# First full kernel for the fused layernorm, novelty-gate and routed-FFN block, written for five hand-synchronised engines in a software pipeline over the batch

A Trainium2 kernel in raw Bass, reviewed for correctness before it was run.

## The reference

~~~python
import numpy as np
import jax
import jax.numpy as jnp
def _softmax(x, axis=-1):
    return jax.nn.softmax(x, axis=axis)
def _gelu(x):
    return jax.nn.gelu(x, approximate=True)
def _silu(x):
    return jax.nn.silu(x)
def _sigmoid(x):
    return jax.nn.sigmoid(x)
def _layernorm(x, axis=-1, eps=1e-05):
    m = jnp.mean(x, axis=axis, keepdims=True)
    v = jnp.var(x, axis=axis, keepdims=True)
    return (x - m) / jnp.sqrt(v + eps)
def _scatter_add(tgt, idx, src, axis=0):
    return tgt.at[idx].add(src)
def _segment_sum(src, seg, n):
    return jax.ops.segment_sum(src, seg, n)
kernel_name = 'mk_prb_d1_jaxref_r4_249968'
def setup_inputs(seed: int=0):
    np.random.seed(seed)
    _w = jnp.asarray
    def _L0_attn_setup():
        import math
        import jax, jax.numpy as jnp
        import numpy as np
        B, T, D = (8, 512, 256)
        def _gelu(x):
            c = math.sqrt(2.0 / math.pi)
            return 0.5 * x * (1.0 + jnp.tanh(c * (x + 0.044715 * x * x * x)))
        def _normalize(x, axis):
            n = jnp.linalg.norm(x, axis=axis, keepdims=True)
            return x / jnp.maximum(n, 1e-12)
        key = jax.random.key(seed)
        k1, k2 = jax.random.split(key)
        x = jax.random.normal(k1, (B, T, D), dtype=jnp.float32)
        ema_out = _normalize(jax.random.normal(k2, (D,), dtype=jnp.float32), 0)[..., 0] if False else None
        ema = jax.random.normal(k2, (D,), dtype=jnp.float32)
        ema = ema / jnp.maximum(jnp.linalg.norm(ema), 1e-12)
        return {'x': x, 'ema_out': ema, 'logit_decay': jnp.float32(math.log(0.9 / 0.1)), 'log_tau': jnp.float32(math.log(2.0)), 'log_blend': jnp.float32(math.log(0.3 / 0.7)), 'logit_blend_seq': jnp.float32(0.0)}
    _L0_attn_in = _L0_attn_setup()
    def _L0_ffn_setup():
        import jax, jax.numpy as jnp
        import numpy as np
        B, S, D = (4, 512, 256)
        P = 9
        DM = D // 4
        EPS = 1e-05
        def _mix(x, mix_kernel):
            xp = jnp.pad(x, ((0, 0), (1, 1), (0, 0)))
            return mix_kernel[0] * xp[:, :-2] + mix_kernel[1] * xp[:, 1:-1] + mix_kernel[2] * xp[:, 2:]
        def _layernorm(h, gamma, beta):
            mu = jnp.mean(h, axis=-1, keepdims=True)
            var = jnp.var(h, axis=-1, keepdims=True)
            return (h - mu) * jax.lax.rsqrt(var + EPS) * gamma + beta
        key = jax.random.key(seed)
        ks = jax.random.split(key, 12)
        sc_in = 1.0 / np.sqrt(D)
        sc_mid = 1.0 / np.sqrt(DM)
        return {'x': jax.random.normal(ks[0], (B, S, D), dtype=jnp.float32), 'mix_kernel': jax.random.normal(ks[1], (3, D), dtype=jnp.float32) * 0.5, 'W1': jax.random.normal(ks[2], (P, D, DM), dtype=jnp.float32) * sc_in, 'b1': jnp.zeros((P, DM), dtype=jnp.float32), 'W2': jax.random.normal(ks[3], (P, DM, D), dtype=jnp.float32) * sc_mid, 'b2': jnp.zeros((P, D), dtype=jnp.float32), 'Wo1': jax.random.normal(ks[4], (D, DM), dtype=jnp.float32) * sc_in, 'bo1': jnp.zeros((DM,), dtype=jnp.float32), 'Wo2': jax.random.normal(ks[5], (DM, P), dtype=jnp.float32) * sc_mid, 'bo2': jnp.zeros((P,), dtype=jnp.float32), 'gamma': jnp.ones((D,), dtype=jnp.float32), 'beta': jnp.zeros((D,), dtype=jnp.float32)}
    _L0_ffn_in = _L0_ffn_setup()
    _d = {'L0_attn_x': _L0_attn_in['x'], 'L0_attn_ema_out': _L0_attn_in['ema_out'], 'L0_attn_logit_decay': _L0_attn_in['logit_decay'], 'L0_attn_log_tau': _L0_attn_in['log_tau'], 'L0_attn_log_blend': _L0_attn_in['log_blend'], 'L0_attn_logit_blend_seq': _L0_attn_in['logit_blend_seq'], 'L0_ffn_mix_kernel': _L0_ffn_in['mix_kernel'], 'L0_ffn_W1': _L0_ffn_in['W1'], 'L0_ffn_b1': _L0_ffn_in['b1'], 'L0_ffn_W2': _L0_ffn_in['W2'], 'L0_ffn_b2': _L0_ffn_in['b2'], 'L0_ffn_Wo1': _L0_ffn_in['Wo1'], 'L0_ffn_bo1': _L0_ffn_in['bo1'], 'L0_ffn_Wo2': _L0_ffn_in['Wo2'], 'L0_ffn_bo2': _L0_ffn_in['bo2'], 'L0_ffn_gamma': _L0_ffn_in['gamma'], 'L0_ffn_beta': _L0_ffn_in['beta']}
    _x0 = _d['L0_attn_x']
    _d['L0_attn_x'] = jax.random.normal(jax.random.fold_in(jax.random.key(seed), 1), (4, 1024, 256), dtype=_x0.dtype)
    del _x0
    return _d
def reference(L0_attn_x, L0_attn_ema_out, L0_attn_logit_decay, L0_attn_log_tau, L0_attn_log_blend, L0_attn_logit_blend_seq, L0_ffn_mix_kernel, L0_ffn_W1, L0_ffn_b1, L0_ffn_W2, L0_ffn_b2, L0_ffn_Wo1, L0_ffn_bo1, L0_ffn_Wo2, L0_ffn_bo2, L0_ffn_gamma, L0_ffn_beta):
    def _L0_attn_ref(x, ema_out, logit_decay, log_tau, log_blend, logit_blend_seq):
        import math
        import jax, jax.numpy as jnp
        import numpy as np
        B, T, D = (8, 512, 256)
        def _gelu(x):
            c = math.sqrt(2.0 / math.pi)
            return 0.5 * x * (1.0 + jnp.tanh(c * (x + 0.044715 * x * x * x)))
        def _normalize(x, axis):
            n = jnp.linalg.norm(x, axis=axis, keepdims=True)
            return x / jnp.maximum(n, 1e-12)
        Bx, Tx, Dx = x.shape
        tau = jnp.exp(log_tau)
        alpha = jax.nn.sigmoid(log_blend)
        w_seq = jax.nn.sigmoid(logit_blend_seq)
        out = _gelu(x)
        out_norm = _normalize(out, -1)
        ema_norm = ema_out / jnp.maximum(jnp.linalg.norm(ema_out), 1e-12)
        ema_sim = jnp.einsum('btd,d->bt', out_norm, ema_norm)
        sim_mat = jnp.einsum('btd,bsd->bts', out_norm, out_norm)
        causal = jnp.tril(jnp.ones((Tx, Tx), dtype=bool), k=-1)
        sim_past = jnp.where(causal[None], sim_mat, -2.0)
        seq_sim = jnp.max(sim_past, axis=-1)
        has_past = (jnp.arange(Tx) > 0)[None, :]
        seq_sim = jnp.where(has_past, seq_sim, ema_sim)
        familiarity = w_seq * seq_sim + (1.0 - w_seq) * ema_sim
        novelty = jnp.exp(-tau * familiarity)
        gate = 1.0 - alpha + alpha * novelty
        return out * gate[..., None]
    def _L0_ffn_ref(x, mix_kernel, W1, b1, W2, b2, Wo1, bo1, Wo2, bo2, gamma, beta):
        import jax, jax.numpy as jnp
        import numpy as np
        B, S, D = (4, 512, 256)
        P = 9
        DM = D // 4
        EPS = 1e-05
        def _mix(x, mix_kernel):
            xp = jnp.pad(x, ((0, 0), (1, 1), (0, 0)))
            return mix_kernel[0] * xp[:, :-2] + mix_kernel[1] * xp[:, 1:-1] + mix_kernel[2] * xp[:, 2:]
        def _layernorm(h, gamma, beta):
            mu = jnp.mean(h, axis=-1, keepdims=True)
            var = jnp.var(h, axis=-1, keepdims=True)
            return (h - mu) * jax.lax.rsqrt(var + EPS) * gamma + beta
        x_mixed = _mix(x, mix_kernel)
        h = jnp.einsum('bsd,pdm->bspm', x_mixed, W1) + b1
        stacked_paths = jnp.einsum('bspm,pmd->bspd', h, W2) + b2
        scores = jnp.tanh(x_mixed @ Wo1 + bo1) @ Wo2 + bo2
        idx = jnp.argmax(scores, axis=-1)
        weights = jax.nn.one_hot(idx, P, dtype=stacked_paths.dtype)
        collapsed = jnp.einsum('bspd,bsp->bsd', stacked_paths, weights)
        return _layernorm(x + collapsed, gamma, beta)
    x = L0_attn_x
    xn = _layernorm(x, axis=-1)
    x = x + _L0_attn_ref(xn, L0_attn_ema_out, L0_attn_logit_decay, L0_attn_log_tau, L0_attn_log_blend, L0_attn_logit_blend_seq) + _L0_ffn_ref(xn, L0_ffn_mix_kernel, L0_ffn_W1, L0_ffn_b1, L0_ffn_W2, L0_ffn_b2, L0_ffn_Wo1, L0_ffn_bo1, L0_ffn_Wo2, L0_ffn_bo2, L0_ffn_gamma, L0_ffn_beta)
    return x
_drawn_inputs = setup_inputs
def setup_inputs(seed=0):
    import zlib
    import numpy as np
    out = dict(_drawn_inputs(seed))
    spreads = {'L0_ffn_b1': (0.0, 0.1),
     'L0_ffn_b2': (0.0, 0.1),
     'L0_ffn_bo1': (0.0, 0.1),
     'L0_ffn_bo2': (0.0, 0.1),
     'L0_ffn_gamma': (1.0, 0.2),
     'L0_ffn_beta': (0.0, 0.1)}
    factors = {}
    for name, (base, spread) in spreads.items():
        noise = np.random.default_rng([zlib.crc32(name.encode()), seed]).standard_normal(out[name].shape)
        drawn = base * np.exp(spread * noise) if base else spread * noise
        out[name] = jnp.asarray(drawn.astype(out[name].dtype))
    for name, factor in factors.items():
        out[name] = (out[name] * factor).astype(out[name].dtype)
    return out
~~~

## The kernel

A first version; none has passed the check yet.

The kernel keeps all four sequences in SBUF and overlaps the front end of sequence b+1 (layernorm, GELU, unit vectors, mixed tokens) with the similarity, gate and expert work of sequence b. Most operands that need near-fp32 accuracy are split into fp16 high and low parts, so for them the PE multiplies fp16 operands and accumulates in fp32. The argmax route becomes a one-hot mask, which the PE expands and which is applied to the hidden activations. Cross-engine hand-offs go through monotone semaphores, with starting credits on some of them standing in for the first trips.

~~~python
from contextlib import ExitStack
import concourse.bass as bass
from concourse import mybir
F32 = mybir.dt.float32
F16 = mybir.dt.float16
ALU = mybir.AluOpType
ACT = mybir.ActivationFunctionType
AX = mybir.AxisListType
RMAX = bass.bass_isa.ReduceOp.max
P = 128
LN_EPS = 1e-5
NORM_MIN = 1e-12
SCALE_MIN = 1e-4
NATURAL = 2.718281828459045
def build(nc, x, ema, log_tau, log_blend, logit_seq, mix_k, W1, b1, W2, b2, Wo1, bo1, Wo2, bo2,
          gamma, beta, out):
    B, T, D = x.shape
    E, _, M = W1.shape
    NT = T // P
    KD = D // P
    GT = 4
    NG = NT // GT
    GW = GT * P
    NJ = E // 2
    NH = NJ + 1
    EM = E * M
    PAD = 32
    CHUNKS = NG * KD
    PIECES = [(t, 0, min(t + 1, 4)) for t in range(4)]
    PIECES += [p for t in range(4, NT) for p in ((t, 0, 4), (t, 4, t + 1))]
    NP = len(PIECES)
    ctx = ExitStack()
    with ctx:
        def sb(name, shape, dt=F32):
            return ctx.enter_context(nc.sbuf_tensor(name, shape, dt))
        def ps(name, shape, dt=F32):
            return ctx.enter_context(nc.psum_tensor(name, shape, dt))
        def sem(name):
            return ctx.enter_context(nc.semaphore(name))
        ident = sb("ident", [P, P])
        ident16 = sb("ident16", [P, P], F16)
        future16 = sb("future16", [P, P], F16)
        prio = sb("prio", [P, GT, E])
        mhalf = sb("mhalf", [P, NT])
        e_base = sb("e_base", [P, NT])
        first_row = sb("first_row", [P, 1])
        not_first = sb("not_first", [P, 1])
        knobs = sb("knobs", [P, 3])
        tau = sb("tau", [P, 8])
        kmix = sb("kmix", [P, 3, KD])
        kabs = sb("kabs", [P, KD])
        ema_n = sb("ema_n", [P, 2])
        ema_col = sb("ema_col", [P, KD])
        ema_hl = sb("ema_hl", [P, KD, 2], F16)
        mixt = sb("mixt", [P, CHUNKS, GW])
        spare = mixt[:, :, :].rearrange("p c w -> p (c w)").rearrange("p (j d) -> p j d", d=D)
        w2s = spare[:, 0:NJ + 1, :]
        b2s = spare[:, NJ + 1, :]
        ema_row = spare[:, NJ + 2, :]
        ema_sq = spare[:, NJ + 3, :]
        z = sb("z", [P, NG, GT, D])
        w1s = z[:, :, :, :].rearrange("p g t d -> p (g t d)")[:, 0:KD * (EM + M)].rearrange("p (k c) -> p k c", k=KD)
        w1h = sb("w1h", [P, KD, EM + M], F16)
        w1l = sb("w1l", [P, KD, EM + M], F16)
        w2h = sb("w2h", [P, NJ + 1, D], F16)
        w2l = sb("w2l", [P, NJ, D], F16)
        b2h = sb("b2h", [P, D], F16)
        tailB = sb("tailB", [P, D], F16)
        b1s = sb("b1s", [P, NJ + 1])
        bo1s = sb("bo1s", [P, 1])
        wo2s = sb("wo2s", [P, E])
        bo2r = sb("bo2r", [P, E])
        gam = sb("gam", [P, D])
        bet = sb("bet", [P, D])
        amax = sb("amax", [P, 6])
        gmax = sb("gmax", [P, 6])
        sc = sb("sc", [P, 24])
        x_sb = sb("x_sb", [P, B, NT, D])
        out_sb = sb("out_sb", [P, B, NT, D])
        uT = sb("uT", [P, B, 2 * KD, T], F16)
        xmT = sb("xmT", [P, B, 2 * KD, T], F16)
        mv = sb("mv", [P, NT, 2])
        var_e = sb("var_e", [P, NT])
        rstd_s = sb("rstd_s", [P, NT])
        rstd = sb("rstd", [P, B, NT])
        nbias = sb("nbias", [P, NT])
        ss = sb("ss", [P, NT])
        ss_b = sb("ss_b", [P, NT])
        rnorm = sb("rnorm", [P, NT])
        expo = sb("expo", [P, NT])
        gate = sb("gate", [P, NT])
        stats = sb("stats", [P, NT, 6])
        xn_st = sb("xn_st", [P, 4, D])
        junk = sb("junk", [P, 2, D], F16)
        uh_st = sb("uh_st", [P, 2, D], F16)
        ul_st = sb("ul_st", [P, 2, D], F16)
        xnT = sb("xnT", [P, KD, T + 2])
        smax = sb("smax", [P, NT, 2])
        seq = sb("seq", [P, NT])
        ems = sb("ems", [P, NT])
        fix = sb("fix", [P, 1])
        novelty = sb("novelty", [P, NT])
        sT = sb("sT", [P, GW])
        sco = sb("sco", [P, GT, E])
        top = sb("top", [P, GT, 2])
        ohp = sb("ohp", [P, GT, PAD], F16)
        ohT = sb("ohT", [PAD, GW], F16)
        pick = sb("pick", [PAD, NH, P], F16)
        mask_sb = sb("mask_sb", [P, 2, GW], F16)
        hm = sb("hm", [P, 2, GW])
        hh = sb("hh", [P, NG, NJ, GW], F16)
        hl = sb("hl", [P, NG, NJ, GW], F16)
        tA = sb("tA", [P, NG, GW], F16)
        tB = sb("tB", [P, NG, GW], F16)
        rc = sb("rc", [P, NG, GT])
        zst = sb("zst", [P, GT, 6])
        zmv = sb("zmv", [P, NG, GT, 2])
        zve = sb("zve", [P, NG, GT])
        zr = sb("zr", [P, NG, GT])
        zb = sb("zb", [P, NG, GT])
        simP = [ps(f"simP{i}", [P, 512]) for i in range(2)]
        trP = ps("trP", [P, 512])
        trU = trP[:, 0:256].bitcast(F16).rearrange("p (c q) -> p c q", c=2 * KD)
        trX = trP[:, 256:512].rearrange("p (k q) -> p k q", k=KD)
        hP = [ps(f"hP{i}", [P, GW]) for i in range(2)]
        maskP = ps("maskP", [P, GW])
        yP = ps("yP", [P, D])
        miscP = ps("miscP", [P, 512])
        scoP = miscP[:, 0:GT * E].rearrange("p (i e) -> p i e", i=GT)
        emaP = miscP[:, 64:64 + 2 * NT].rearrange("p (t c) -> p t c", c=2)
        settled = sem("settled")
        w_loaded = sem("w_loaded")
        x_loaded = sem("x_loaded")
        pool_c = sem("pool_c")
        consts = sem("consts")
        amax_ready = sem("amax_ready")
        gmax_ready = sem("gmax_ready")
        knobs_in = sem("knobs_in")
        knobs_exp = sem("knobs_exp")
        ema_ss = sem("ema_ss")
        ema_rn = sem("ema_rn")
        dve_setup = sem("dve_setup")
        weights_ready = sem("weights_ready")
        st_ready = sem("st_ready")
        mv_ready = sem("mv_ready")
        var_ready = sem("var_ready")
        rstd_kept = sem("rstd_kept")
        rstd_ready = sem("rstd_ready")
        nb_ready = sem("nb_ready")
        xn_ready = sem("xn_ready")
        gelu_done = sem("gelu_done")
        tx_done = sem("tx_done")
        xe_done = sem("xe_done")
        ss_ready = sem("ss_ready")
        ss_bounded = sem("ss_bounded")
        rn_ready = sem("rn_ready")
        uh_ready = sem("uh_ready")
        ul_ready = sem("ul_ready")
        tu_done = sem("tu_done")
        ue_done = sem("ue_done")
        m0_done = sem("m0_done")
        m1_done = sem("m1_done")
        m2_done = sem("m2_done")
        xh_done = sem("xh_done")
        xl_done = sem("xl_done")
        sim_ready = sem("sim_ready")
        sim_free = sem("sim_free")
        ema_ready = sem("ema_ready")
        fam_c = sem("fam_c")
        expo_ready = sem("expo_ready")
        nov_ready = sem("nov_ready")
        gate_ready = sem("gate_ready")
        h_ready = sem("h_ready")
        tanh_done = sem("tanh_done")
        sco_ready = sem("sco_ready")
        arg_c = sem("arg_c")
        oh_ready = sem("oh_ready")
        ohTP_ready = sem("ohTP_ready")
        ohT_ready = sem("ohT_ready")
        maskP_ready = sem("maskP_ready")
        mask_ready = sem("mask_ready")
        hm_done = sem("hm_done")
        hi_done = sem("hi_done")
        lo_done = sem("lo_done")
        y_ready = sem("y_ready")
        z_done = sem("z_done")
        zs_c = sem("zs_c")
        zmv_ready = sem("zmv_ready")
        zve_ready = sem("zve_ready")
        zr_ready = sem("zr_ready")
        w_norm = sem("w_norm")
        zb_ready = sem("zb_ready")
        pool_g = sem("pool_g")
        w_affine = sem("w_affine")
        a_done = sem("a_done")
        o_ready = sem("o_ready")
        stored = sem("stored")
        def need(eng, s, v):
            if not isinstance(v, int) or v > 0:
                eng.wait_ge(s, v)
        loads = [
            (knobs[:, 0:1], log_tau.partition_broadcast(P)),
            (knobs[:, 1:2], log_blend.partition_broadcast(P)),
            (knobs[:, 2:3], logit_seq.partition_broadcast(P)),
            (ema_row[:, :], ema.partition_broadcast(P)),
            (bo2r[:, :], bo2.partition_broadcast(P)),
            (gam[:, :], gamma.partition_broadcast(P)),
            (bet[:, :], beta.partition_broadcast(P)),
            (wo2s[M:2 * M, :], Wo2),
            (bo1s[M:2 * M, :], bo1.rearrange("(m o) -> m o", o=1)),
            (b1s[:, 0:NJ], b1[0:2 * NJ, :].rearrange("(j a) m -> (a m) j", a=2)),
            (b1s[0:M, NJ:NJ + 1], b1[E - 1:E, :].rearrange("o m -> m o")),
            (w2s[:, 0:NJ, :], W2[0:2 * NJ].rearrange("(j a) m d -> (a m) j d", a=2)),
            (w2s[0:M, NJ, :], W2[E - 1]),
            (w2s[M:2 * M, NJ, :], W2[E - 1]),
            (b2s[M:M + E, :], b2),
            (b2s[M + PAD:M + PAD + E, :], b2),
            (ema_col[:, :], ema.rearrange("(k p) -> p k", p=P)),
        ]
        for k in range(KD):
            loads += [
                (w1s[:, k, 0:EM].rearrange("p (e m) -> p e m", e=E),
                 W1[:, k * P:(k + 1) * P, :].rearrange("e p m -> p e m")),
                (w1s[:, k, EM:EM + M], Wo1[k * P:(k + 1) * P, :]),
                (kmix[:, :, k], mix_k[:, k * P:(k + 1) * P].rearrange("j p -> p j")),
            ]
        def settle(eng):
            eng.sem_inc(settled, 1)
        block = ctx.enter_context(nc.Block())
        def schedule(eng, front_stats, sim, front_tile, front_norm, gates, ffn, front_unit, front_mix):
            def front(n):
                front_stats(n)
                for t in range(NT):
                    front_tile(n, t)
                front_norm(n)
                front_unit(n)
                front_mix(n)
            def batch(b, following):
                if following is not None:
                    front_stats(following)
                for t in range(NT):
                    sim(b, t)
                    if following is not None:
                        front_tile(following, t)
                if following is not None:
                    front_norm(following)
                gates(b)
                ffn(b, 0)
                if following is not None:
                    front_unit(following)
                ffn(b, 1)
                if following is not None:
                    front_mix(following)
            front(0)
            with eng.Fori(0, B - 1) as b:
                batch(b, b + 1)
            batch(B - 1, None)
        def nothing(*_):
            pass
        @block.sync
        def _(sp):
            xv = x.rearrange("b (t p) d -> b p t d", p=P)
            sp.dma_start(x_sb[:, 0], xv[0]).then_inc(x_loaded, 16)
            sp.wait_ge(consts, 1)
            for dst, src in loads:
                sp.dma_start(dst, src, allow_slow_non_contiguous=True).then_inc(w_loaded, 16)
            for n in range(1, B):
                sp.wait_ge(x_loaded, 16 * n)
                sp.dma_start(x_sb[:, n], xv[n]).then_inc(x_loaded, 16)
            ov = out.rearrange("b (g t p) d -> b g p t d", p=P, t=GT)
            def ffn(b, g):
                sp.wait_ge(o_ready, NG * b + g + 1)
                sp.dma_start(ov[b, g], out_sb[:, b, g * GT:(g + 1) * GT]).then_inc(stored, 16)
            schedule(sp, nothing, nothing, nothing, nothing, nothing, ffn, nothing, nothing)
            sp.wait_ge(stored, 16 * NG * B)
        @block.gpsimd
        def _(pool):
            count = [0]
            def link(ins):
                count[0] += 1
                ins.then_inc(pool_c, 1)
                pool.wait_ge(pool_c, count[0])
            nc.gpsimd.memset(b1s[:, :], 0.0)
            nc.gpsimd.memset(amax[:, :], 0.0)
            nc.gpsimd.memset(b2s[:, :], 0.0).then_inc(consts, 1)
            nc.gpsimd.memset(xnT[:, :, 0:1], 0.0)
            nc.gpsimd.memset(xnT[:, :, T + 1:T + 2], 0.0)
            nc.gpsimd.memset(ohp[:, :, :], 0.0)
            nc.gpsimd.memset(smax[:, :, :], -8.0)
            nc.gpsimd.memset(mhalf[:, :], -0.5)
            nc.gpsimd.memset(e_base[:, :], NATURAL)
            nc.gpsimd.memset(first_row[:, :], 0.0)
            nc.gpsimd.memset(not_first[:, :], 1.0)
            nc.gpsimd.memset(future16[:, :], 0.0)
            nc.gpsimd.memset(ident16[:, :], 0.0)
            nc.gpsimd.memset(pick[:, :, :], 0.0)
            nc.gpsimd.iota(prio[:, :, :], pattern=[[0, GT], [-1, E]], base=E, channel_multiplier=0,
                           allow_small_or_imprecise_dtypes=True)
            link(nc.gpsimd.memset(ident[:, :], 0.0))
            nc.gpsimd.affine_select(out=ident[:, :], in_=ident[:, :], compare_op=ALU.not_equal, fill=1.0,
                                    base=0, pattern=[[-1, P]], channel_multiplier=1)
            nc.gpsimd.affine_select(out=ident16[:, :], in_=ident16[:, :], compare_op=ALU.not_equal, fill=1.0,
                                    base=0, pattern=[[-1, P]], channel_multiplier=1)
            nc.gpsimd.affine_select(out=pick[:, 0, 0:M], in_=pick[:, 0, 0:M], compare_op=ALU.not_equal, fill=1.0,
                                    base=1 - E, pattern=[[0, M]], channel_multiplier=1)
            own = pick[:, 0, M:P].rearrange("e (r c) -> e r c", c=PAD)
            nc.gpsimd.affine_select(out=own, in_=own, compare_op=ALU.not_equal, fill=1.0,
                                    base=0, pattern=[[0, 2], [-1, PAD]], channel_multiplier=1)
            pairs = pick[:, 1:NH, :].rearrange("e q (a m) -> e q a m", a=2)
            nc.gpsimd.affine_select(out=pairs, in_=pairs, compare_op=ALU.not_equal, fill=1.0,
                                    base=0, pattern=[[-2, NJ], [-1, 2], [0, M]], channel_multiplier=1)
            nc.gpsimd.affine_select(out=future16[:, :], in_=future16[:, :], compare_op=ALU.is_gt, fill=-4.0,
                                    base=0, pattern=[[-1, P]], channel_multiplier=1)
            nc.gpsimd.affine_select(out=first_row[:, :], in_=first_row[:, :], compare_op=ALU.not_equal, fill=1.0,
                                    base=0, pattern=[[0, 1]], channel_multiplier=1)
            nc.gpsimd.affine_select(out=not_first[:, :], in_=not_first[:, :], compare_op=ALU.not_equal, fill=0.0,
                                    base=0, pattern=[[0, 1]], channel_multiplier=1).then_inc(consts, 1)
            setup_done = [False]
            def setup():
                pool.wait_ge(amax_ready, 1)
                nc.gpsimd.partition_all_reduce(gmax[:, :], amax[:, :], P, RMAX).then_inc(gmax_ready, 1)
                pool.wait_ge(knobs_in, 1)
                nc.gpsimd.tensor_tensor(knobs[:, :], e_base[:, 0:3], knobs[:, :], ALU.pow).then_inc(knobs_exp, 1)
                pool.wait_ge(ema_ss, 1)
                nc.gpsimd.tensor_tensor(ema_n[:, 1:2], ema_n[:, 0:1], mhalf[:, 0:1], ALU.pow).then_inc(ema_rn, 1)
            def front_stats(n):
                pool.wait_ge(var_ready, n + 1)
                nc.gpsimd.tensor_tensor(rstd_s[:, :], var_e[:, :], mhalf[:, :], ALU.pow).then_inc(rstd_ready, 1)
                if not setup_done[0]:
                    setup_done[0] = True
                    setup()
            def front_norm(n):
                pool.wait_ge(ss_bounded, n + 1)
                nc.gpsimd.tensor_tensor(rnorm[:, :], ss_b[:, :], mhalf[:, :], ALU.pow).then_inc(rn_ready, 1)
            def gates(b):
                pool.wait_ge(expo_ready, b + 2)
                nc.gpsimd.tensor_tensor(novelty[:, :], e_base[:, :], expo[:, :], ALU.pow).then_inc(nov_ready, 1)
            def ffn(b, g):
                G = NG * b + g
                for q in range(NH):
                    H = NH * G + q
                    s = (NH * g + q) % 2
                    pool.wait_ge(hi_done, H + 1)
                    if q == 0:
                        nc.gpsimd.tensor_tensor(tA[M:2 * M, g], hm[0:M, s], tA[0:M, g],
                                                ALU.subtract).then_inc(lo_done, 1)
                    else:
                        if q == 1:
                            pool.wait_ge(lo_done, H + 2)
                        nc.gpsimd.tensor_tensor(hl[:, g, q - 1], hm[:, s], hh[:, g, q - 1],
                                                ALU.subtract).then_inc(lo_done, 1)
                pool.wait_ge(zve_ready, G + 1)
                nc.gpsimd.tensor_tensor(zr[:, g], zve[:, g], mhalf[:, 0:GT], ALU.pow).then_inc(zr_ready, 1)
                for i in range(GT):
                    Y = GT * G + i
                    pool.wait_ge(w_norm, Y + 1)
                    nc.gpsimd.tensor_tensor(z[:, g, i], z[:, g, i], gam[:, :], ALU.mult).then_inc(pool_g, 1)
                    pool.wait_ge(pool_g, Y + 1)
                    nc.gpsimd.tensor_tensor(z[:, g, i], z[:, g, i], bet[:, :], ALU.add).then_inc(w_affine, 1)
            nc.gpsimd.sem_inc(lo_done, 2)
            schedule(pool, front_stats, nothing, nothing, front_norm, gates, ffn, nothing, nothing)
        @block.scalar
        def _(act):
            def front_tile(n, t):
                act.wait_ge(xn_ready, NT * n + t + 1)
                settle(act)
                nc.scalar.activation(out_sb[:, n, t], xn_st[:, t % 4], ACT.Gelu_apprx_tanh).then_inc(gelu_done, 1)
                act.wait_ge(tx_done, NT * n + t + 1)
                if t == 0:
                    need(act, m2_done, CHUNKS * n)
                nc.scalar.copy(xnT[:, :, 1 + t * P:1 + (t + 1) * P], trX[:, :, :]).then_inc(xe_done, 1)
            def front_norm(n):
                act.wait_ge(gelu_done, NT * n + NT)
                need(act, ss_ready, NT * n)
                for t in range(NT):
                    if t >= 2:
                        act.wait_ge(ss_ready, NT * n + t - 1)
                    settle(act)
                    nc.scalar.activation(junk[:, t % 2], out_sb[:, n, t], ACT.Square,
                                         accum_out=ss[:, t:t + 1]).then_inc(ss_ready, 1)
                need(act, tu_done, NT * n)
                act.wait_ge(rn_ready, n + 1)
            def front_unit(n):
                for t in range(NT):
                    if t >= 2:
                        act.wait_ge(tu_done, NT * n + t - 1)
                    settle(act)
                    nc.scalar.activation(uh_st[:, t % 2], out_sb[:, n, t], ACT.Copy,
                                         scale=rnorm[:, t:t + 1]).then_inc(uh_ready, 1)
            def front_mix(n):
                act.wait_ge(xe_done, NT * n + NT)
                act.wait_ge(weights_ready, 1)
                for c in range(CHUNKS):
                    h, k = divmod(c, KD)
                    need(act, xl_done, CHUNKS * (n - 1) + c + 1 if not isinstance(n, int) or n else 0)
                    nc.scalar.activation(mixt[:, c], xnT[:, k, h * GW:(h + 1) * GW], ACT.Copy,
                                         scale=kmix[:, 0, k:k + 1]).then_inc(m0_done, 1)
                for c in range(CHUNKS):
                    h, k = divmod(c, KD)
                    act.wait_ge(m2_done, CHUNKS * n + c + 1)
                    settle(act)
                    nc.scalar.copy(xmT[:, n, k, h * GW:(h + 1) * GW], mixt[:, c]).then_inc(xh_done, 1)
            def ffn(b, g):
                G = NG * b + g
                act.wait_ge(h_ready, NH * G + 1)
                nc.scalar.activation(sT[M:2 * M, :], hP[(NH * g) % 2][M:2 * M, :], ACT.Tanh,
                                     bias=bo1s[M:2 * M, :], scale=sc[M:2 * M, 8:9]).then_inc(tanh_done, 1)
                act.wait_ge(y_ready, GT * G + GT)
                def mask(q):
                    H = NH * G + q
                    act.wait_ge(maskP_ready, H + 1)
                    act.wait_ge(hm_done, H + 1)
                    s = (NH * g + q) % 2
                    if q == 0:
                        nc.scalar.copy(mask_sb[0:M, s], maskP[0:M, :])
                        nc.scalar.copy(tB[M:2 * M, g], maskP[M:2 * M, :]).then_inc(mask_ready, 1)
                    else:
                        nc.scalar.copy(mask_sb[:, s], maskP[:, :]).then_inc(mask_ready, 1)
                def high(q):
                    H = NH * G + q
                    s = (NH * g + q) % 2
                    act.wait_ge(hm_done, H + 3)
                    if q == 0:
                        nc.scalar.copy(tB[0:M, g], hm[0:M, s])
                        nc.scalar.copy(tA[0:M, g], hm[0:M, s]).then_inc(hi_done, 1)
                    else:
                        nc.scalar.copy(hh[:, g, q - 1], hm[:, s]).then_inc(hi_done, 1)
                act.wait_ge(ohTP_ready, G + 1)
                nc.scalar.copy(ohT[:, :], maskP[0:PAD, :]).then_inc(ohT_ready, 1)
                mask(0)
                for q in range(1, NH):
                    mask(q)
                    high(q - 1)
                high(NH - 1)
            nc.scalar.sem_inc(mask_ready, 1)
            schedule(act, nothing, nothing, front_tile, front_norm, nothing, ffn, front_unit, front_mix)
        @block.vector
        def _(dve):
            count = [0]
            def mark(ins):
                count[0] += 1
                ins.then_inc(dve_setup, 1)
            def link(ins):
                mark(ins)
                dve.wait_ge(dve_setup, count[0])
            ts = nc.vector.tensor_scalar
            stt = nc.vector.scalar_tensor_tensor
            def setup():
                dve.wait_ge(w_loaded, 16 * len(loads))
                dve.wait_ge(consts, 2)
                ts(knobs[:, 1:3], knobs[:, 1:3], -1.0, None, ALU.mult).then_inc(knobs_in, 1)
                mark(nc.vector.tensor_tensor(ema_sq[:, :], ema_row[:, :], ema_row[:, :], ALU.mult))
                link(nc.vector.tensor_reduce(kabs[:, :], kmix[:, :, :].rearrange("p j k -> p k j"), AX.X, ALU.add,
                                             apply_absolute_value=True))
                mark(nc.vector.reduce_sum(ema_n[:, 0:1], ema_sq[:, :], AX.X))
                nc.vector.reduce_max(amax[:, 0:1], kabs[:, :], AX.X)
                for col, src in ((1, w1s[:, :, 0:EM]), (2, w1s[:, :, EM:EM + M]), (3, w2s[:, :, :]),
                                 (4, b1s[:, :]), (5, b2s[:, :])):
                    last = nc.vector.tensor_reduce(amax[:, col:col + 1], src, AX.XY if len(src.shape) == 3 else AX.X, ALU.max,
                                                   apply_absolute_value=True)
                last.then_inc(amax_ready, 1)
                dve.wait_ge(dve_setup, count[0])
                ts(ema_n[:, 0:1], ema_n[:, 0:1], NORM_MIN * NORM_MIN, None, ALU.max).then_inc(ema_ss, 1)
                dve.wait_ge(knobs_exp, 1)
                link(ts(tau[:, 3:5], knobs[:, 1:3], 1.0, None, ALU.add))
                link(nc.vector.reciprocal(tau[:, 5:7], tau[:, 3:5]))
                nc.vector.tensor_copy(tau[:, 1:2], tau[:, 5:6])
                ts(tau[:, 2:3], tau[:, 5:6], -1.0, 1.0, ALU.mult, ALU.add)
                link(ts(tau[:, 7:8], knobs[:, 0:1], -1.0, None, ALU.mult))
                link(nc.vector.tensor_tensor(tau[:, 3:4], tau[:, 6:7], tau[:, 7:8], ALU.mult))
                link(nc.vector.tensor_tensor(tau[:, 4:5], tau[:, 7:8], tau[:, 3:4], ALU.subtract))
                dve.wait_ge(ema_rn, 1)
                link(ts(ema_col[:, :], ema_col[:, :], ema_n[:, 1:2], None, ALU.mult))
                link(nc.vector.tensor_copy(ema_hl[:, :, 0], ema_col[:, :]))
                nc.vector.tensor_tensor(ema_hl[:, :, 1], ema_col[:, :], ema_hl[:, :, 0], ALU.subtract)
                dve.wait_ge(gmax_ready, 1)
                def col(i):
                    return sc[:, i:i + 1]
                link(ts(col(0), gmax[:, 0:1], SCALE_MIN, None, ALU.max))
                link(nc.vector.reciprocal(col(1), col(0)))
                ts(kmix[:, :, :], kmix[:, :, :], col(1), None, ALU.mult)
                link(ts(col(2), gmax[:, 4:5], col(1), SCALE_MIN, ALU.mult, ALU.max))
                link(nc.vector.tensor_tensor(col(2), col(2), gmax[:, 1:2], ALU.max))
                link(nc.vector.reciprocal(col(3), col(2)))
                link(nc.vector.tensor_tensor(col(4), col(2), col(0), ALU.mult))
                link(nc.vector.reciprocal(col(5), col(4)))
                link(ts(col(6), gmax[:, 2:3], SCALE_MIN, None, ALU.max))
                link(nc.vector.reciprocal(col(7), col(6)))
                nc.vector.tensor_tensor(col(8), col(6), col(0), ALU.mult)
                link(ts(col(9), gmax[:, 5:6], col(5), SCALE_MIN, ALU.mult, ALU.max))
                link(nc.vector.tensor_tensor(col(9), col(9), gmax[:, 3:4], ALU.max))
                link(nc.vector.reciprocal(col(10), col(9)))
                link(nc.vector.tensor_tensor(col(11), col(4), col(9), ALU.mult))
                link(nc.vector.reciprocal(col(12), col(11)))
                link(nc.vector.tensor_tensor(col(13), col(12), col(12), ALU.mult))
                link(ts(col(13), col(13), LN_EPS, None, ALU.mult))
                ts(b1s[:, :], b1s[:, :], col(5), None, ALU.mult)
                ts(w1s[:, :, 0:EM], w1s[:, :, 0:EM], col(3), None, ALU.mult)
                ts(w1s[:, :, EM:EM + M], w1s[:, :, EM:EM + M], col(7), None, ALU.mult)
                ts(w2s[:, :, :], w2s[:, :, :], col(10), None, ALU.mult)
                link(ts(b2s[:, :], b2s[:, :], col(12), None, ALU.mult))
                nc.vector.tensor_copy(w1h[:, :, :], w1s[:, :, :])
                nc.vector.tensor_copy(w2h[:, :, :], w2s[:, :, :])
                link(nc.vector.tensor_copy(b2h[:, :], b2s[:, :]))
                nc.vector.tensor_tensor(w1l[:, :, :], w1s[:, :, :], w1h[:, :, :], ALU.subtract)
                nc.vector.tensor_tensor(w2l[:, :, :], w2s[:, 0:NJ, :], w2h[:, 0:NJ, :], ALU.subtract)
                nc.vector.tensor_tensor(tailB[0:M, :], w2s[0:M, NJ, :], w2h[0:M, NJ, :], ALU.subtract)
                nc.vector.tensor_copy(tailB[M:M + PAD, :], b2h[M:M + PAD, :])
                nc.vector.tensor_tensor(tailB[M + PAD:P, :], b2s[M + PAD:P, :], b2h[M + PAD:P, :],
                                        ALU.subtract).then_inc(weights_ready, 1)
            setup_done = [False]
            def front_stats(n):
                dve.wait_ge(x_loaded, 16 * (n + 1))
                for t in range(NT):
                    last = nc.vector.bn_stats(stats[:, t], x_sb[:, n, t])
                last.then_inc(st_ready, 1)
                dve.wait_ge(st_ready, n + 1)
                settle(dve)
                for t in range(NT):
                    last = nc.vector.bn_aggr(mv[:, t], stats[:, t])
                last.then_inc(mv_ready, 1)
                dve.wait_ge(mv_ready, n + 1)
                ts(var_e[:, :], mv[:, :, 1], LN_EPS, None, ALU.add).then_inc(var_ready, 1)
                dve.wait_ge(rstd_ready, n + 1)
                nc.vector.tensor_copy(rstd[:, n], rstd_s[:, :]).then_inc(rstd_kept, 1)
                stt(nbias[:, :], mv[:, :, 0], -1.0, rstd_s[:, :], ALU.mult, ALU.mult).then_inc(nb_ready, 1)
                dve.wait_ge(nb_ready, n + 1)
                if not setup_done[0]:
                    setup_done[0] = True
                    setup()
            def front_tile(n, t):
                need(dve, tx_done, NT * n + t - 3)
                need(dve, gelu_done, NT * n + t - 3)
                ts(xn_st[:, t % 4], x_sb[:, n, t], rstd_s[:, t:t + 1], nbias[:, t:t + 1],
                   ALU.mult, ALU.add).then_inc(xn_ready, 1)
            def front_norm(n):
                dve.wait_ge(ss_ready, NT * n + NT)
                ts(ss_b[:, :], ss[:, :], NORM_MIN * NORM_MIN, None, ALU.max).then_inc(ss_bounded, 1)
            def front_unit(n):
                dve.wait_ge(rn_ready, n + 1)
                def split(t):
                    dve.wait_ge(uh_ready, NT * n + t + 1)
                    stt(ul_st[:, t % 2], out_sb[:, n, t], rnorm[:, t:t + 1], uh_st[:, t % 2],
                        ALU.mult, ALU.subtract).then_inc(ul_ready, 1)
                def keep(t):
                    dve.wait_ge(tu_done, NT * n + t + 1)
                    nc.vector.tensor_copy(uT[:, n, :, t * P:(t + 1) * P], trU).then_inc(ue_done, 1)
                split(0)
                for t in range(1, NT):
                    split(t)
                    keep(t - 1)
                keep(NT - 1)
            def front_mix(n):
                for c in range(CHUNKS):
                    h, k = divmod(c, KD)
                    dve.wait_ge(m0_done, CHUNKS * n + c + 1)
                    stt(mixt[:, c], xnT[:, k, 1 + h * GW:1 + (h + 1) * GW], kmix[:, 1, k:k + 1], mixt[:, c],
                        ALU.mult, ALU.add).then_inc(m1_done, 1)
                for c in range(CHUNKS):
                    h, k = divmod(c, KD)
                    dve.wait_ge(m1_done, CHUNKS * n + c + 1)
                    stt(mixt[:, c], xnT[:, k, 2 + h * GW:2 + (h + 1) * GW], kmix[:, 2, k:k + 1], mixt[:, c],
                        ALU.mult, ALU.add).then_inc(m2_done, 1)
                for c in range(CHUNKS):
                    h, k = divmod(c, KD)
                    dve.wait_ge(xh_done, CHUNKS * n + c + 1)
                    nc.vector.tensor_tensor(xmT[:, n, KD + k, h * GW:(h + 1) * GW], mixt[:, c],
                                            xmT[:, n, k, h * GW:(h + 1) * GW],
                                            ALU.subtract).then_inc(xl_done, 1)
            def sim(b, t):
                for q, (tt, lo, hi) in enumerate(PIECES):
                    if tt == t:
                        dve.wait_ge(sim_ready, NP * b + q + 1)
                        nc.vector.reduce_max(smax[:, t, lo // 4:lo // 4 + 1], simP[q % 2][:, 0:(hi - lo) * P],
                                             AX.X).then_inc(sim_free, 1)
            def gates(b):
                n = [0]
                def chain(ins):
                    n[0] += 1
                    ins.then_inc(fam_c, 1)
                    dve.wait_ge(fam_c, 5 * b + n[0])
                dve.wait_ge(sim_free, NP * b + NP + 2)
                chain(nc.vector.tensor_tensor(seq[:, :], smax[:, :, 0], smax[:, :, 1], ALU.max))
                dve.wait_ge(ema_ready, b + 1)
                chain(nc.vector.reduce_sum(ems[:, :], emaP, AX.X))
                chain(ts(fix[:, :], ems[:, 0:1], first_row[:, :], None, ALU.mult))
                chain(stt(seq[:, 0:1], seq[:, 0:1], not_first[:, :], fix[:, :], ALU.mult, ALU.add))
                chain(ts(expo[:, :], seq[:, :], tau[:, 3:4], None, ALU.mult))
                stt(expo[:, :], ems[:, :], tau[:, 4:5], expo[:, :], ALU.mult, ALU.add).then_inc(expo_ready, 1)
                dve.wait_ge(nov_ready, b + 1)
                ts(gate[:, :], novelty[:, :], tau[:, 1:2], tau[:, 2:3], ALU.mult, ALU.add).then_inc(gate_ready, 1)
            def ffn(b, g):
                G = NG * b + g
                n = [0]
                def chain(ins):
                    n[0] += 1
                    ins.then_inc(arg_c, 1)
                    dve.wait_ge(arg_c, 5 * G + n[0])
                def over(v):
                    return v.to_broadcast([P, GT, E])
                dve.wait_ge(sco_ready, G + 1)
                chain(nc.vector.tensor_tensor(sco[:, :, :], scoP, bo2r[:, :].unsqueeze(1).to_broadcast([P, GT, E]),
                                              ALU.add))
                chain(nc.vector.reduce_max(top[:, :, 0], sco[:, :, :], AX.X))
                chain(nc.vector.tensor_tensor(sco[:, :, :], sco[:, :, :], over(top[:, :, 0:1]), ALU.is_ge))
                chain(nc.vector.tensor_tensor(sco[:, :, :], sco[:, :, :], prio[:, :, :], ALU.mult))
                chain(nc.vector.reduce_max(top[:, :, 1], sco[:, :, :], AX.X))
                nc.vector.tensor_tensor(ohp[:, :, 0:E], sco[:, :, :], over(top[:, :, 1:2]),
                                        ALU.is_equal).then_inc(oh_ready, 1)
                for q in range(NH):
                    H = NH * G + q
                    s = (NH * g + q) % 2
                    r = M if q == 0 else P
                    dve.wait_ge(h_ready, H + 1)
                    dve.wait_ge(mask_ready, H + 2)
                    dve.wait_ge(lo_done, H + 1)
                    bias = b1s[0:M, NJ:NJ + 1] if q == 0 else b1s[:, q - 1:q]
                    stt(hm[0:r, s], hP[s][0:r, :], bias, mask_sb[0:r, s], ALU.add, ALU.mult).then_inc(hm_done, 1)
                dve.wait_ge(rstd_kept, b + 1)
                ts(rc[:, g], rstd[:, b, g * GT:(g + 1) * GT], sc[:, 12:13], None, ALU.mult).then_inc(zs_c, 1)
                dve.wait_ge(zs_c, 2 * G + 1)
                for i in range(GT):
                    Y = GT * G + i
                    dve.wait_ge(y_ready, Y + 1 + 2 * GT)
                    stt(z[:, g, i], x_sb[:, b, g * GT + i], rc[:, g, i:i + 1], yP[:, :], ALU.mult,
                        ALU.add).then_inc(z_done, 1)
                dve.wait_ge(z_done, GT * G + GT + 2)
                for i in range(GT):
                    last = nc.vector.bn_stats(zst[:, i], z[:, g, i])
                last.then_inc(zs_c, 1)
                dve.wait_ge(zs_c, 2 * G + 2)
                dve.wait_ge(gate_ready, b + 1)
                for i in range(GT):
                    t = g * GT + i
                    stt(out_sb[:, b, t], out_sb[:, b, t], gate[:, t:t + 1], x_sb[:, b, t],
                        ALU.mult, ALU.add).then_inc(a_done, 1)
                for i in range(GT):
                    last = nc.vector.bn_aggr(zmv[:, g, i], zst[:, i])
                last.then_inc(zmv_ready, 1)
                dve.wait_ge(zmv_ready, G + 1)
                ts(zve[:, g], zmv[:, g, :, 1], sc[:, 13:14], None, ALU.add).then_inc(zve_ready, 1)
                dve.wait_ge(zr_ready, G + 1)
                stt(zb[:, g], zmv[:, g, :, 0], -1.0, zr[:, g], ALU.mult, ALU.mult).then_inc(zb_ready, 1)
                dve.wait_ge(zb_ready, G + 1)
                for i in range(GT):
                    ts(z[:, g, i], z[:, g, i], zr[:, g, i:i + 1], zb[:, g, i:i + 1],
                       ALU.mult, ALU.add).then_inc(w_norm, 1)
                for i in range(GT):
                    Y = GT * G + i
                    dve.wait_ge(w_affine, Y + 1)
                    dve.wait_ge(a_done, Y + 1)
                    t = g * GT + i
                    last = nc.vector.tensor_tensor(out_sb[:, b, t], out_sb[:, b, t], z[:, g, i], ALU.add)
                last.then_inc(o_ready, 1)
            nc.vector.sem_inc(sim_free, 2)
            nc.vector.sem_inc(expo_ready, 1)
            nc.vector.sem_inc(hm_done, 2)
            nc.vector.sem_inc(z_done, 2)
            schedule(dve, front_stats, sim, front_tile, front_norm, gates, ffn, front_unit, front_mix)
        @block.tensor
        def _(pe):
            mm = nc.tensor.matmul
            def front_tile(n, t):
                if isinstance(n, int) and n == 0 and t == 0:
                    pe.wait_ge(consts, 2)
                pe.wait_ge(xn_ready, NT * n + t + 1)
                need(pe, xe_done, NT * n + t)
                if t == 0:
                    need(pe, ue_done, NT * n)
                for k in range(KD):
                    last = nc.tensor.transpose(trX[:, k], xn_st[:, t % 4, k * P:(k + 1) * P], ident[:, :])
                last.then_inc(tx_done, 1)
            def front_unit(n):
                pe.wait_ge(xe_done, NT * n + NT)
                for t in range(NT):
                    pe.wait_ge(ul_ready, NT * n + t + 1)
                    need(pe, ue_done, NT * n + t)
                    for part, st in enumerate((uh_st, ul_st)):
                        for k in range(KD):
                            last = nc.tensor.transpose(trU[:, part * KD + k], st[:, t % 2, k * P:(k + 1) * P],
                                                       ident16[:, :])
                    last.then_inc(tu_done, 1)
            PAIRS = ((0, 0), (0, 1), (1, 0))
            def sim(b, t):
                if t == 0:
                    pe.wait_ge(ue_done, NT * b + NT)
                for q, (tt, lo, hi) in enumerate(PIECES):
                    if tt != t:
                        continue
                    pe.wait_ge(sim_free, NP * b + q + 1)
                    w = (hi - lo) * P
                    bank = simP[q % 2]
                    steps = [(i, j, k) for i, j in PAIRS for k in range(KD)]
                    for n, (i, j, k) in enumerate(steps):
                        last = mm(bank[:, 0:w], uT[:, b, i * KD + k, t * P:(t + 1) * P],
                                  uT[:, b, j * KD + k, lo * P:hi * P], start=(n == 0), stop=(n == len(steps) - 1))
                        if n == 0 and hi == t + 1:
                            mm(bank[:, w - P:w], ident16[:, :], future16[:, :], start=False, stop=False)
                    last.then_inc(sim_ready, 1)
                if t == 0:
                    pe.wait_ge(expo_ready, b + 1)
                    pe.wait_ge(weights_ready, 1)
                for n, (i, k) in enumerate((i, k) for i in range(2) for k in range(KD)):
                    last = mm(emaP[:, t], uT[:, b, i * KD + k, t * P:(t + 1) * P], ema_hl[:, k, :],
                              start=(n == 0), stop=(n == 2 * KD - 1))
                if t == NT - 1:
                    last.then_inc(ema_ready, 1)
            def ffn(b, g):
                G = NG * b + g
                tok = slice(g * GW, (g + 1) * GW)
                def hidden(q):
                    H = NH * G + q
                    pe.wait_ge(hm_done, H + 1)
                    cols = slice(NJ * 2 * M, NJ * 2 * M + P) if q == 0 else slice((q - 1) * P, q * P)
                    steps = [(i, j, k) for i, j in PAIRS for k in range(KD)]
                    for n, (i, j, k) in enumerate(steps):
                        last = mm(hP[(NH * g + q) % 2][:, :], (w1h, w1l)[i][:, k, cols],
                                  xmT[:, b, j * KD + k, tok], start=(n == 0), stop=(n == len(steps) - 1))
                    last.then_inc(h_ready, 1)
                def masks(q):
                    H = NH * G + q
                    pe.wait_ge(mask_ready, H + 1)
                    if q == 0:
                        pe.wait_ge(ohT_ready, G + 1)
                    mm(maskP[:, :], pick[:, q, :], ohT[:, :], start=True,
                       stop=True).then_inc(maskP_ready, 1)
                pe.wait_ge(xl_done, CHUNKS * b + KD * (g + 1))
                hidden(0)
                hidden(1)
                pe.wait_ge(tanh_done, G + 1)
                if g == 0:
                    pe.wait_ge(expo_ready, b + 2)
                for i in range(GT):
                    last = mm(scoP[:, i], sT[M:2 * M, i * P:(i + 1) * P], wo2s[M:2 * M, :], start=True, stop=True)
                last.then_inc(sco_ready, 1)
                pe.wait_ge(oh_ready, G + 1)
                pe.wait_ge(mask_ready, NH * G + 1)
                for i in range(GT):
                    last = mm(maskP[0:PAD, i * P:(i + 1) * P], ohp[:, i, :], ident16[:, :], start=True, stop=True)
                last.then_inc(ohTP_ready, 1)
                masks(0)
                masks(1)
                for q in range(2, NH):
                    hidden(q)
                    masks(q)
                for i in range(GT):
                    Y = GT * G + i
                    pe.wait_ge(z_done, Y + 2)
                    if i == 0:
                        pe.wait_ge(lo_done, 2 + NH * (G + 1))
                    cols = slice(i * P, (i + 1) * P)
                    mm(yP[:, :], tA[:, g, cols], w2h[:, NJ], start=True, stop=False)
                    mm(yP[:, :], tB[:, g, cols], tailB[:, :], start=False, stop=False)
                    for j in range(NJ):
                        mm(yP[:, :], hh[:, g, j, cols], w2h[:, j], start=False, stop=False)
                        mm(yP[:, :], hl[:, g, j, cols], w2h[:, j], start=False, stop=False)
                        last = mm(yP[:, :], hh[:, g, j, cols], w2l[:, j], start=False, stop=(j == NJ - 1))
                    last.then_inc(y_ready, 1)
            pe.sem_inc(y_ready, 2 * GT)
            schedule(pe, nothing, sim, front_tile, nothing, nothing, ffn, front_unit, nothing)
_INS = ["L0_attn_x", "L0_attn_ema_out", "L0_attn_log_tau", "L0_attn_log_blend", "L0_attn_logit_blend_seq",
        "L0_ffn_mix_kernel", "L0_ffn_W1", "L0_ffn_b1", "L0_ffn_W2", "L0_ffn_b2", "L0_ffn_Wo1", "L0_ffn_bo1",
        "L0_ffn_Wo2", "L0_ffn_bo2", "L0_ffn_gamma", "L0_ffn_beta"]
def kernel(**inputs):
    import numpy as _np
    import concourse.bacc as _bacc
    from concourse import mybir as _mybir
    from concourse.bass_utils import run_bass_kernel_spmd as _run
    nc = _bacc.Bacc("TRN2", target_bir_lowering=False, num_devices=1)
    arrays, args = {}, []
    for name in _INS:
        a = _np.ascontiguousarray(inputs[name])
        if a.ndim == 0:
            a = a.reshape(1)
        arrays[f"in_{name}"] = a
        args.append(nc.dram_tensor(f"in_{name}", a.shape, _mybir.dt.from_np(a.dtype), kind="ExternalInput").ap())
    shape = arrays["in_L0_attn_x"].shape
    out = nc.dram_tensor("out_0", shape, _mybir.dt.float32, kind="ExternalOutput").ap()
    build(nc, *args, out)
    r = _run(nc, [arrays], core_ids=[0])
    return r.results[0]["out_0"]
~~~

## The check

The check is the build for the chip, then a run in the instruction-level simulator with its race detector on. The run must end, and the outputs must be finite and agree with the reference within bounds. The ways it can end:

A. it passes
B. a data race: two accesses to the same memory (SBUF, PSUM or DRAM) that nothing orders, a PSUM bank conflict among them
C. a semaphore race: a wait that different increments can meet, or an increment or clear that is not ordered with a wait and can change what the wait sees
D. deadlock or hang: instructions wait on each other for ever, whether the build finds the cycle, the simulator stops, or the run times out
E. NaN or inf turns up in an output or on the way
F. wrong values: finite, but they differ from the reference by more than the check allows
G. a read of memory that was never written or still holds another tile's data, or an access out of bounds
H. the build refuses the kernel: no space, an operand or instruction that the hardware rules do not allow, or a check of the builder such as low-precision accumulation
I. the chip stops the program with an error

## The review, before the run

Sizes: NT=8, KD=2, NG=2, GT=4, NJ=4, NH=5, NP=12, CHUNKS=4.

**Space.** SBUF sums to about 209,700 bytes per partition. The four large buffers take 131,072 of that. The Trainium skill's SBUF page gives about 208 KiB (212,992) usable, so it fits with roughly 3 KB left before padding. PSUM needs eight tensors in eight banks, provided `yP` ([P, 256]) is padded to a full bank.

**Credits against waits.**
- `sim_free` starts at 2. PE waits `NP * b + q + 1`, so the piece two back has been read. NP is even, so `simP[q % 2]` keeps its parity across batches.
- `hm_done` starts at 2, and `hidden(q)` waits H+1. NH*G has the parity of NH*g, so the slots agree on all engines.
- `lo_done` starts at 2. DVE waits H+1 to reuse `hm`, and PE waits `2 + NH * (G + 1)` before `yP`.
- `y_ready` starts at 8. ACT waits 4G+4, which means group G-2 is finished with `tA`, `tB`, `hh` and `hl`. DVE waits Y+9.
- `fam_c` and `arg_c` each count five links per trip, and `zs_c` counts two.
- Each compute counter that is waited on has one producer in order. `w_loaded` (23 loads) and `stored` are waited on only at their full totals, and `x_loaded` is issued serially. `settled` is raised by two engines but nobody waits on it.

**PSUM banks.**
- `trU` and `trX` share a bank. `front_tile` waits `ue_done, NT * n` at t=0, and `front_unit` waits `xe_done, NT * n + NT`, so the two phases never overlap.
- In `hP`, ACT's tanh reads rows 64–127. It precedes `mask_ready`, which DVE awaits before reading rows 0–63.
- In `miscP`, the `emaP` writes wait `expo_ready, b + 1`. The `scoP` writes wait `expo_ready, b + 2` at g=0, and otherwise follow the previous `oh_ready`.
- If `yP` were not padded, `miscP` would start in its bank. PE's `emaP` write for the next batch would then be unordered with DVE's last `yP` read.

**Aliases and reuse.**
- `mixt` also holds the W2/b2 staging. ACT waits `weights_ready` before its first write, then `xl_done` on later trips.
- `z` holds the W1 staging, which only DVE reads, in `setup`; DVE's wait on `y_ready` before it writes `z` comes behind PE's wait on `weights_ready`.
- `xnT` is rewritten after `m2_done`.
- `xn_st` has four slots, guarded by `tx_done` and `gelu_done` at `NT * n + t - 3`.
- `uh_st` and `ul_st` are guarded by `tu_done`.
- `rnorm`, `rstd_s` and `ss` are each rewritten only after a chain that passes their last reader.

**Same-engine read after write.** The setup chain uses `link` wherever a result is read next. The gate, argmax and layernorm chains wait on their own semaphores. Uncounted instructions are covered by a later completion on the same in-order engine.

**Progress.** At step q, ACT runs `mask(q)` and then `high(q - 1)`. DVE's step q needs low part q-2, whose `high(q - 2)` precedes `mask(q)`. `split`/`keep` against PE's single `trU` also closes without a cycle.

**Uninitialised data.** `b1s`, `b2s`, `ohp`, `smax` and the `xnT` edges are memset. Only rows 64–127 of `sT`, `wo2s` and `bo1s` are read. `tA` and `tB` are filled in both halves.

**Mathematics.**
- Masked similarities carry -4, below any real cosine. Row 0 takes the EMA value through `first_row`.
- `z` omits the mean of xn, and layernorm removes that row constant. Epsilon is scaled by `col(12)` squared.
- Ties go to the first index through `prio`.
- Scores carry about 1e-6 of error, so a route flip among 4096 tokens is unlikely.

**Operand rules.** No two-input Vector instruction mixes starting quadrants or takes two PSUM tensors. GpSimd never touches PSUM.

**Least trusted.** The Pool write `tA[M:2 * M, g]` takes inputs at partitions 0–63 and writes 64–127. Its two inputs start together, so the unequal-input refusal does not apply. Behind it come Pool `ALU.pow`, the narrow SBUF margin and the `yP` padding. None shows an actual violation in the code.

Chances: A 60%, B 12%, C 2%, D 3%, E 1%, F 7%, G 2%, H 12%, I 1%.

Forecast: A.

## The result

The version passed the check.

## Why

One passing run settles that this version builds, ends and agrees. The reasons below come from reading the code, since no variant with a part left out was run.

**Two-slot hidden path.** `hP`, `hm` and `mask_sb` rotate on `(NH * g + q) % 2`. With NH=5 and NG=2 a batch has ten steps, an even number, so b may be left out.
- `hm_done` starts at 2. The wait `pe.wait_ge(hm_done, H + 1)` therefore means that steps up to H-2 have been read, and the slot is free.
- `lo_done` also starts at 2. DVE's `dve.wait_ge(lo_done, H + 1)` covers both the Pool reader and, through `hi_done`, the ACT reader of the old `hm`.
- One credit more on `hm_done` would let PE overwrite a bank that DVE may still read. One credit fewer than needed could stall the first steps.

**Operands of the output matmuls.** `tA`, `tB`, `hh` and `hl` have one slot per g. `y_ready` starts at 8, so `act.wait_ge(y_ready, GT * G + GT)` leaves 4(G-1) real increments. That is every tile through group G-2, the last user of the slot. Pool writes its low parts only after ACT's `hi_done`.

**Shared PSUM banks.** `trU` and `trX` share `trP`.
- `need(pe, ue_done, NT * n)` at t=0 keeps the next tile transposes behind DVE's last read of `trU`.
- `pe.wait_ge(xe_done, NT * n + NT)` keeps the unit transposes behind ACT's last read of `trX`.
- In `miscP`, `expo_ready` keeps the `scoP` writes behind DVE's read of `emaP`, and PE's wait on `oh_ready` keeps the next `emaP` writes behind DVE's last read of `scoP`. The credit of 1 makes b+1 mean the previous batch and b+2 this one. Waiting for b+1 before `scoP` would let PE write that bank while DVE could still read `emaP`.

**Single buffers.** `sT`, `ohT` and `ohp` have one copy each. ACT rewrites `sT` after `h_ready` of the new group, which comes from a PE matmul later than the old score matmuls. ACT rewrites `ohT` after the new `ohTP_ready`, and DVE rewrites `ohp` after the new `sco_ready`. Both come later in PE order than the old readers.

**Aliased staging.** W2 and b2 are staged inside `mixt`. ACT's `act.wait_ge(weights_ready, 1)` precedes its first write there, and that increment is on the last setup instruction. The order also follows from `xn_ready`: DVE issues `setup()` before its first `front_tile`, and ACT waits for those tiles before `front_mix`, so the `weights_ready` wait states outright what DVE's program order already gives.

**Dependent steps on one engine.** Results read next on the same engine are linked through `dve_setup`, `fam_c`, `arg_c`, `zs_c` or `pool_c`, or through a semaphore of their own such as `mv_ready`, `m1_done`, `zmv_ready` or `pool_g`. The per-trip totals match: five links in `gates`, five in the argmax, two in `zs_c`.

**Numbers.** High-high, high-low and low-high products form one accumulation group. The causal term uses `start=False` after the group's first matmul, so it adds. A `start=True` there would clear the bits, and the group's first product would be lost: the causal term would overwrite it in its own columns, and the next product in the others. Dropping the mean of xn from `z` is harmless, because layernorm removes a row constant. `col(13)` scales epsilon by the square of `col(12)`.

**Not settled.** PE's next `emaP` write and DVE's last `yP` read have no semaphore between them. The pass fits separate banks for the two, but no allocation is printed. Nor is the margin of the comparison, the spare SBUF as the builder counts it, or what the `settle` increments are for. Nothing waits on `settled`.

## On a chip

The pass is no measurement on silicon of the Gelu, Tanh and Pool `pow` results; the Trainium skill's ScalarE page says activation tables are fits to a budget and not exact. A route could flip where two scores nearly tie, and the Pool write from partitions 0–63 into 64–127 has no measurement shown for it. A chip run is not run.

## The review in hindsight

The forecast was right. The deciding step was to turn each starting credit into "which earlier step has finished", as in the line that `sim_free` starts at 2 and the wait is `NP * b + q + 1`, "so the piece two back has been read". Doing this for `hm_done`, `lo_done` and `y_ready`, and checking that the slot parity agrees when b is left out, closed the places where a race was likeliest.

It also found a pair with no semaphore, the next `emaP` write against the last `yP` read, and tied it to bank padding. It could not close that point, and put the padding among the doubts where it belonged.

There is a real gap. The single-buffered `sT`, `ohT` and `ohp` were not traced for reuse across groups: for `sT` the review says only which rows are read. Their order rests on PE issue order plus `h_ready`, `ohTP_ready` and `sco_ready`, and could have been shown in three lines. The estimate of score error at about 1e-6 was given without working; the pass does not confirm that figure.

## What to carry to other kernels

In a kernel synchronised by hand, rewrite every wait as "credit plus finished steps" and name the last step it guarantees, then compare that with the last user of the slot. Check that a slot index which leaves out the outer loop keeps its parity across that loop. For tensors that share a PSUM bank, look for an ordering by bank and not by address, as the Trainium skill's PSUM page asks. Trace single-buffered tensors as carefully as rotating ones, since their safety often rests on the issue order of another engine.
